# A change to a kernel

A Trainium2 kernel in raw Bass. Each change is traced through the code before it is run; then its result is given, and at the end why.

## The inputs

From the reference program:

~~~python
kernel_name = 'mk_seq_preln_d1_jaxref_r8_11cc29'
~~~

The reference program's inputs, by name, type and shape:

~~~text
L0_attn_x: float32 [4, 256, 512]
L0_attn_in_proj_w: float32 [18560, 512]
L0_attn_conv_w: float32 [10240, 1, 4]
L0_attn_conv_b: float32 [10240]
L0_attn_dt_bias: float32 [128]
L0_attn_A_log: float32 [128]
L0_attn_D: float32 [128]
L0_attn_norm_w: float32 [8192]
L0_attn_out_proj_w: float32 [512, 8192]
L0_ffn_w1: float32 [1792, 512]
L0_ffn_w1_scale: float32 [14, 4]
L0_ffn_w3: float32 [1792, 512]
L0_ffn_w3_scale: float32 [14, 4]
L0_ffn_w2: float32 [512, 1792]
L0_ffn_w2_scale: float32 [4, 14]
~~~

## The kernel

This version passes the check below. Parts that the changes do not touch are left out, as marked.

~~~python
from contextlib import ExitStack
import concourse.bass as bass
from concourse import mybir
F32 = mybir.dt.float32
F32R = mybir.dt.float32r
BF16 = mybir.dt.bfloat16
ALU = mybir.AluOpType
ACT = mybir.ActivationFunctionType
AX = mybir.AxisListType.X
P = 128
B, S, HID = 4, 256, 512
H, HD, N, G, K = 128, 64, 128, 8, 4
INTER = H * HD
TOK = B * S
HALF = TOK // 2
TT = TOK // P
KD = HID // P
TILES = INTER // P
TPG = TILES // G
PAR = K + 3
FF = 1792
FC = 256
NFC = FF // FC
QB = 128
FP8_MAX = 448.0
# ... lines 26 to 31 stand in the diff
    def at(self, g, j, n):
        return g * (TPG * self.step + self.win) + j * self.step + (self.start + n)
    def window(self, g, n):
        return g * (TPG * self.step + self.win) + (TPG * self.step + self.start + n)
def over_tiles(eng, step, window):
    with eng.Fori(0, G - 1) as g:
        with eng.Fori(0, TPG // 2 - 1) as p:
            step(g, 2 * p, 0, True, True, True)
# ... lines 40 to 49 left out
BLOCKS = [(t, kk) for t in range(TT) for kk in range(2)]
LAST_BLOCKS = [(0, 0), (1, 0), (2, 0), (0, 1), (1, 1), (2, 1)] + BLOCKS[6:]
# ... lines 52 to 70 left out
def mamba_ffn(nc, x, win, wdt, par, parbc, dt_bias, a_log, wout, w1, w3, w2, s1, s3, s2, out):
    rows = nc.dram_tensor("rows", (H, 2, PARTS, B, P), BF16, kind="Internal").ap()
    faded = nc.dram_tensor("faded", (H, HALF), F32, kind="Internal").ap()
    with ExitStack() as ctx:
        def sb(name, shape, dt=F32):
            return ctx.enter_context(nc.sbuf_tensor(name, shape, dt))
        def sem(name):
            return ctx.enter_context(nc.semaphore(name))
        xhi = sb("xhi", [P, KD, TOK], F32R)
        xlo = sb("xlo", [P, KD, TOK], F32R)
        gated = sb("gated", [P, TPG, TOK])
        resid = sb("resid", [P, TT, HID])
        wo_hi = sb("wo_hi", [P, TPG, HID], F32R)
        wo_lo = sb("wo_lo", [P, TPG, HID], F32R)
        wo_raw = sb("wo_raw", [P, HID])
        w_raw = sb("w_raw", [P, 2, HID])
        w_hi = sb("w_hi", [P, 2, 2, HID], F32R)
        w_lo = sb("w_lo", [P, 2, 2, HID], F32R)
# ... lines 89 to 91 left out
        hs = sb("hs", [P, 2, TOK])
        gate = sb("gate", [P, 2, TOK])
# ... lines 94 to 103 left out
        after, bias_bc, nega_bc, after_back = [sq[:, i * P:(i + 1) * P] for i in range(4)]
        sums = [hs[:, 1, i * P:(i + 1) * P] for i in range(2)]
# ... lines 106 to 114 left out
        rstd = sb("rstd", [P, TT])
        minus_half = sb("minus_half", [P, TT])
        rg = sb("rg", [P, TT])
        qs, qr = [fade_s[:, i, 0:2 * KD].rearrange("p (a n) -> p a n", a=2) for i in range(2)]
        flat = gated[:, :, :].rearrange("p a f -> p (a f)")
        xn = flat[:, 0:2 * HID].rearrange("p (a f) -> p a f", a=2)
        pre = [flat[:, i * TOK:(i + 1) * TOK] for i in range(TPG)]
        dtv, dte, dtu, dtl, dtq, dta = pre[1:7]
        wdt_raw = pre[7][:, 0:HID]
        dt_heads = xdt[:, :, :].rearrange("p t f -> p (t f)")
        acum, rem = dtv, dtu
        parts = flat[:, 4 * TOK:6 * TOK].bitcast(BF16)[:, 0:PARTS * TOK].rearrange("p (k f) -> p k f", k=PARTS)
# ... lines 127 to 146 left out
        ypair = ctx.enter_context(nc.psum_tensor("y", [P, 2 * HALF], F32))
        ybank = [ypair[:, 0:HALF], ypair[:, HALF:2 * HALF]]
        misc, trb = decay[1][:, 0:HALF], decay[1][:, HALF:2 * HALF]
        xbank = proj + diff
        nbank = [trb, misc]
        bc_banks = ((diff, proj), (proj, diff))
        def turned_round(ap, h):
            ap = ap.rearrange("p (c l) -> p c l", l=P)
            return ap[:, :, ::-1] if h else ap
        s_x = [sem(f"x{t}_loaded") for t in range(TT)]
        s_par = sem("params_loaded")
        s_wdt = sem("wdt_loaded")
        s_ffs = sem("ffn_scales_loaded")
        s_const = sem("consts_made")
        s_marks = sem("batch_marks_copied")
# ... lines 162 to 168 stand in the diff
        s_held_p = sem("held_pool")
        s_dtp = sem("dt_projected")
        s_dtc = sem("dt_copied")
        s_dtt = sem("dt_transposed")
        s_dtv = sem("dt_biased")
        s_abs = sem("softplus_abs")
        s_th = sem("softplus_tanh")
        s_exp = sem("softplus_exp")
# ... lines 177 to 182 left out
        s_cumread = sem("cumulative_sums_read")
        s_part = [sem(f"exact_part{k}") for k in range(PARTS)]
        s_rest = [sem(f"rest_of_parts{k}") for k in range(2)]
# ... lines 186 to 195 left out
        upper = Tally(sem("w_upper"), 6, 2, 2)
        ready = Tally(sem("proj_ready"), 8, 4, 4)
# ... lines 198 to 200 left out
        tanh = Tally(sem("tanh_done"), 8, 4, 4)
        silu = Tally(sem("silu_done"), 6, 2, 4)
        turned = Tally(sem("hs_transposed"), 0, 1)
# ... lines 204 to 242 left out
        def halves(t, h):
            return t[:, h * HALF:(h + 1) * HALF]
        def turned_to(n, t):
            return diff[t % 2] if n is n2 else xbank[t % 4]
        def out_bank(t, nxt):
            return ybank[t % 2] if nxt or t > 2 else (proj[0], proj[1], diff[1])[t]
        def tokens(t, kk):
            ap = gated[:, 4 * kk:4 * kk + 4, t * P:(t + 1) * P]
# ... lines 251 to 254 left out
        def _(sp):
            for t in range(0, TT, 2):
                sp.dma_start(resid[:, t, :], x[t * P:(t + 1) * P, :]).then_inc(s_x[t], 16)
            sp.dma_start(wdt_raw, wdt).then_inc(s_wdt, 16)
            sp.dma_start(bias_bc, dt_bias.partition_broadcast(P)).then_inc(s_par, 16)
            def load_pair(n, before):
                for i in range(2):
                    if before is not None:
                        sp.wait_ge(split.sem, before + (i - 1))
                    sp.dma_start(w_raw[:, i, :], win[n, i, :, :]).then_inc(s_raw[i], 16)
            for k, n in enumerate((1, 0, 2)):
                load_pair(n, 2 * k if k else None)
            def load_rows(t, par_):
                for z in range(2):
                    for head in range(2):
                        first = 32 * (2 * z + head)
                        src = rows[bass.ds(2 * t + head, 1), z, :, :, :]
                        sp.dma_start(row_r[first:first + PARTS, par_, :], src.rearrange("a k b l -> (a k) (b l)"))\
                            .then_inc(s_rowq[par_], 16)
                        sp.dma_start(row_l[first + PARTS:first + PARTS + PARTS * B, par_, :],
                                     src.rearrange("a k b l -> (a k b) l")).then_inc(s_rowq[par_], 16)
            def load_fade(t):
                for head in range(2):
                    sp.dma_start(fade_l[:, head, :], faded[bass.ds(2 * t + head, 1), :]
                                 .rearrange("a f -> (a f)").partition_broadcast(P)).then_inc(s_fade, 16)
            sp.wait_ge(s_const, 12)
            for q in range(1, 4):
                sp.dma_start(row_r[32 * q + PARTS:32 * q + PARTS + PARTS * B, :, :],
                             row_r[PARTS:PARTS + PARTS * B, :, :]).then_inc(s_marks, 16)
            for k in range(PARTS):
# ... lines 285 to 291 stand in the diff
                        .then_inc(s_rows, 16)
            sp.wait_ge(s_rows, 32 * PARTS)
            load_rows(0, 0)
            sp.wait_ge(s_faded, 16)
            load_fade(0)
            def step(g, j, par_, nxt, nxt2, ahead):
                if nxt2:
                    load_pair(9 * g + j + 3, split.at(g, j, 0))
                sp.wait_ge(wolo.sem, wolo.at(g, j, 0))
                sp.dma_start(wo_raw[:, :], wout[TPG * g + j, :, :]).then_inc(woraw.sem, 16)
                if nxt:
                    sp.wait_ge(dready.sem, dready.at(g, j, 0))
                    load_rows(TPG * g + j + 1, 1 - par_)
                    sp.wait_ge(pdone.sem, pdone.at(g, j, 1))
# ... lines 306 to 309 left out
            over_tiles(sp, step, window)
            sp.wait_ge(yready.sem, yready.window(G - 1, 0))
            sp.wait_ge(mdone.sem, mdone.window(G - 1, 0))
            def load_ffn(c, first):
                for w, src in enumerate((w1, w3, w2)):
                    if not first:
                        sp.wait_ge(f_hid, 3 * c + w - 2)
                        sp.wait_ge(f_lod, 3 * c + w - 2)
                    sp.dma_start(f_raw[w], src[c, :, :].rearrange("p (k f) -> p k f", k=f_raw[w].shape[1]))\
                        .then_inc(f_ld[w], 16)
            sp.dma_start(s1_sb[:, :, :, :], s1.partition_broadcast(P)).then_inc(s_ffs, 16)
            sp.dma_start(s3_sb[:, :, :, :], s3.partition_broadcast(P)).then_inc(s_ffs, 16)
            sp.dma_start(s2_sb[:, :, :, :], s2.partition_broadcast(P)).then_inc(s_ffs, 16)
            load_ffn(0, True)
            with sp.Fori(1, NFC) as c:
                load_ffn(c, False)
            for t in range(TT):
                sp.wait_ge(f_acc, TT * (NFC - 1) + t + 3)
                sp.dma_start(out[t * P:(t + 1) * P, :], resid[:, t, :]).then_inc(s_out, 16)
            sp.wait_ge(s_out, 16 * TT)
        @block.gpsimd
        def _(pool):
            e = nc.gpsimd
            pool.sem_inc(gdone.sem, 2)
            pool.sem_inc(sacc.sem, 2)
            pool.sem_inc(glo.sem, 2)
            pool.sem_inc(wolo.sem, 1)
            e.memset(ident[:, :], 0.0).then_inc(s_const, 1)
            e.memset(hs[:, 1, 0:2 * P], 1.0).then_inc(s_const, 1)
# ... lines 339 to 362 left out
            e.tensor_copy(upto[:, :, :], hs[:, 1, 0:2 * P].rearrange("p (z l) -> p z l", z=2)).then_inc(s_sums, 1)
            def roots(n, nmv, at, first, count):
                pool.wait_ge(s_mv, nmv)
                cols = slice(first, first + count)
                e.tensor_scalar(rstd[:, cols], mv[:, cols, 1:2].rearrange("p t a -> p (t a)"), EPS, None, ALU.add)\
                    .then_inc(n["var"], 1)
                pool.wait_ge(n["var"], at)
                e.tensor_tensor(rstd[:, cols], rstd[:, cols], minus_half[:, cols], ALU.pow).then_inc(n["rstd"], 1)
# ... lines 371 to 374 left out
            e.tensor_tensor(wo_lo[:, 0, :], wdt_raw, wo_hi[:, 0, :].bitcast(F32), ALU.subtract)\
                .then_inc(s_wdt_split, 1)
            def split_piece(slot, i, parts):
                pool.wait_ge(upper.sem, parts + (i + 1))
                e.tensor_tensor(w_lo[:, slot, i, :], w_raw[:, i, :],
                                w_hi[:, slot, i, :].bitcast(F32), ALU.subtract).then_inc(split.sem, 1)
            def split_pair(slot, parts):
                for i in range(2):
# ... lines 383 to 393 stand in the diff
                pool.wait_ge(cbd.sem, cbd.at(g, 0, 0))
                pool.wait_ge(yready.sem, yready.at(g, j, 0))
                e.tensor_tensor(M[:, 4:6, :], fade_l[:, :, :], cb[:, 1:2, :].broadcast_to([P, 2, HALF]), ALU.mult)\
                    .then_inc(pdone.sem, 1)
            weigh_past(0, 0)
            def lower(g, i, nxt):
                t, kk = (BLOCKS if nxt else LAST_BLOCKS)[i]
# ... lines 401 to 408 left out
                e.tensor_tensor(g_lo[:, i % 2, :, :], tokens(t, kk), g_hi[:, i % 2, :, :].bitcast(F32), ALU.subtract)\
                    .then_inc(glo.sem, 1)
            def step(g, j, par_, nxt, nxt2, ahead):
# ... lines 412 to 414 left out
                e.tensor_tensor(wo_lo[:, bass.ds(j, 1), :].rearrange("p a f -> p (a f)"), wo_raw[:, :],
                                wo_hi[:, bass.ds(j, 1), :].rearrange("p a f -> p (a f)").bitcast(F32),
                                ALU.subtract).then_inc(wolo.sem, 1)
                if not nxt2:
                    lower(g, 0 if nxt else 2, False)
                if nxt:
                    pool.wait_ge(ghi.sem, ghi.at(g, 0, 0))
                    pool.wait_ge(glo.sem, glo.at(g, 0, 0))
                    for h in range(2):
                        pool.wait_ge(ysum.sem, ysum.at(g, j, h + 1))
                        pool.wait_ge(taken.sem, taken.at(g, j, 0))
                        e.tensor_tensor(gated[:, bass.ds(j, 1), h * HALF:(h + 1) * HALF],
                                        hs[:, par_:par_ + 1, h * HALF:(h + 1) * HALF],
                                        gate[:, par_:par_ + 1, h * HALF:(h + 1) * HALF], ALU.mult)\
# ... lines 429 to 431 left out
                if nxt and not nxt2:
                    lower(g, 1, False)
                pool.wait_ge(zeroed.sem, zeroed.at(g, 0, 0))
                for h in range(2):
                    square = sq[:, :]
                    if nxt2:
                        pool.wait_ge(gdone.sem, gdone.at(g, j, h + 1))
                        pool.wait_ge(sacc.sem, sacc.at(g, j, h))
                        pool.sem_inc(s_held_p)
                        one = gated[:, bass.ds(j, 1), h * HALF:(h + 1) * HALF].rearrange("p a f -> p (a f)")
                        e.tensor_tensor(square, one, one, ALU.mult).then_inc(sqs.sem, 1)
                    else:
                        square = halves(gate[:, par_, :], h)
                        pool.wait_ge(sacc.sem, sacc.at(g, j, h))
                    pool.wait_ge(sqs.sem, sqs.at(g, j, h + 1))
                    total = turned_round(halves(sqacc, h), 0)
                    e.tensor_tensor(total, total, turned_round(square, h), ALU.add)\
                        .then_inc(sacc.sem, 1)
            def window(g, nxt):
# ... lines 451 to 455 left out
                for i in range(0 if nxt else 4, 16):
                    lower(g, i, nxt)
# ... lines 458 to 461 left out
                    if not nxt:
                        if i == 5 or (i > 5 and i % 2 == 0):
                            done = i // 2 - 2
                            roots(n2, TT + done + 1, done + 1, done, 1)
# ... lines 466 to 473 left out
                if not nxt:
                    roots(n2, 2 * TT - 1, TT - 1, TT - 2, 1)
# ... lines 476 to 478 left out
                    roots(n2, 2 * TT, TT, TT - 1, 1)
            def dequantise(c, w):
                sc = (s1_sb, s3_sb, s2_sb)[w]
                pool.wait_ge(f_ld[w], 16 * c + 16)
                if w < 2:
                    raw = f_raw[w].rearrange("p k (n f) -> p n k f", n=2)
                    scale = sc[:, bass.ds(c, 1), :, :].rearrange("p a n k -> p (a n) k")
                else:
                    raw = f_raw[w].rearrange("p k (n f) -> p k n f", n=4)
                    scale = sc[:, bass.ds(c, 1), :, :].rearrange("p a k n -> p (a k) n")
                shape = list(raw.shape)
                e.tensor_tensor(raw, raw, scale.unsqueeze(3).broadcast_to(shape), ALU.mult).then_inc(f_deq, 1)
            def ffn_lower(c, par_, w):
                pool.wait_ge(f_hid, 3 * c + w + 1)
                e.tensor_tensor(f_split(up_lo, down_lo, par_, w), f_raw[w],
                                f_split(up_hi, down_hi, par_, w).bitcast(F32), ALU.subtract).then_inc(f_lod, 1)
# ... lines 495 to 505 left out
        def _(act):
            e = nc.scalar
            act.sem_inc(ghi.sem, 1)
            for t in range(1, TT, 2):
                act.dma_start(resid[:, t, :], x[t * P:(t + 1) * P, :]).then_inc(s_x[t], 16)
            act.dma_start(nega_bc, a_log.partition_broadcast(P)).then_inc(s_par, 16)
            act.dma_start(par_sb[:, :, :], par).then_inc(s_par, 16)
            act.dma_start(parbc_sb[:, :, :, :], parbc).then_inc(s_par, 16)
            def x_upper(n, t):
# ... lines 515 to 520 stand in the diff
                    e.copy(w_hi[:, slot, i, :], w_raw[:, i, :]).then_inc(upper.sem, 1)
            act.wait_ge(s_wdt, 16)
            e.copy(wo_hi[:, 0, :], wdt_raw).then_inc(s_wdt_split, 1)
            for t in range(TT):
                x_upper(n1, t)
            upper_pair(1, 0)
            for h in range(2):
                act.wait_ge(s_dtp, h + 1)
                e.copy(turned_round(halves(dt_heads, h), 0), turned_round(ybank[h][:, :], h)).then_inc(s_dtc, 1)
            upper_pair(0, 1)
            def tap3(h, weights, nready, vfree, banks=proj):
# ... lines 532 to 535 left out
                act.sem_inc(s_held_a)
                e.activation(v[:, h, :], banks[h][:, :], ACT.Identity, bias=weights(K), scale=weights(K - 1))\
# ... lines 538 to 542 left out
            def hs_tanh(dst, h, ntaken):
                act.wait_ge(taken.sem, ntaken)
                e.activation(turned_round(halves(dst, h), 0), turned_round(v[:, h, :], h), ACT.Tanh)\
                    .then_inc(tanh.sem, 1)
            def gate_tanh(dst, h, nready, banks=proj):
                act.wait_ge(ready.sem, nready)
                e.activation(turned_round(halves(dst, h), 0), turned_round(banks[h][:, :], h), ACT.Tanh, scale=0.5)\
                    .then_inc(tanh.sem, 1)
# ... lines 551 to 553 left out
            e.activation(dtq, dte, ACT.Tanh, scale=0.5).then_inc(s_th, 1)
            act.wait_ge(s_th, 1)
            e.activation(dte, dte, ACT.Exp, scale=-1.0).then_inc(s_exp, 1)
# ... lines 557 to 560 left out
            tap3(1, w, 2, None, bc_banks[0][0])
            act.wait_ge(s_par, 64)
            e.activation(nega_bc, nega_bc, ACT.Exp).then_inc(s_expa, 1)
            hs_tanh(bc[:, 0, :], 0, 1)
            act.wait_ge(s_cum, 1)
            for h in range(2):
                e.copy(halves(acum, h), ybank[h][:, :]).then_inc(s_cumread, 1)
            hs_tanh(bc[:, 0, :], 1, 2)
# ... lines 569 to 576 stand in the diff
                    .then_inc(s_fade_l, 1)
# ... lines 578 to 588 stand in the diff
            tap3(1, w, 6, 4, diff)
# ... lines 590 to 598 stand in the diff
                    tap3(h, w, r0 + 2 * i + h + 1, s0 + 2 * i + h - 1, bc_banks[1][i])
                for h in range(2):
                    if h and between:
                        between()
                    hs_tanh(bc[:, i, :], h, k0 + 2 * i + h + 1)
            def bounded(g, j, z):
                act.wait_ge(dready.sem, dready.at(g, j, z + 1))
                e.activation(decay[z][:, :], decay[z][:, :], ACT.Relu, scale=-1.0).then_inc(dbound.sem, 1)
            def exponential(g, j, z):
                act.wait_ge(dbound.sem, dbound.at(g, j, z + 1))
                e.activation(decay[z][:, :], decay[z][:, :], ACT.Exp, scale=-1.0).then_inc(edone.sem, 1)
# ... lines 610 to 615 left out
            def g_upper(g, i, nxt):
                t, kk = (BLOCKS if nxt else LAST_BLOCKS)[i]
# ... lines 618 to 623 left out
                e.copy(g_hi[:, i % 2, :, :], tokens(t, kk)).then_inc(ghi.sem, 1)
            def step(g, j, par_, nxt, nxt2, ahead):
# ... lines 626 to 633 left out
                e.activation(wo_raw[:, :], wo_raw[:, :], ACT.Copy,
                             scale=par_sb[:, bass.ds(TPG * g + j, 1), K + 2:K + 3].rearrange("p a b -> p (a b)"))\
# ... lines 636 to 639 left out
                e.copy(wo_hi[:, bass.ds(j, 1), :].rearrange("p a f -> p (a f)"), wo_raw[:, :])\
# ... lines 641 to 644 left out
                if nxt:
                    act.wait_ge(gdone.sem, gdone.at(g, j, 0))
                    hs_tanh(hs[:, 1 - par_, :], 0, taken.at(g, j, 1))
                if ahead:
                    bounded(g, j + 1, 0)
                if nxt:
                    hs_tanh(hs[:, 1 - par_, :], 1, taken.at(g, j, 2))
                if ahead:
                    bounded(g, j + 1, 1)
                if nxt:
                    gate_tanh(gate[:, 1 - par_, :], 0, ready.at(g, j, 3))
# ... lines 656 to 658 left out
                if nxt:
                    gate_tanh(gate[:, 1 - par_, :], 1, ready.at(g, j, 4))
                if not nxt2:
                    for h in range(2):
                        act.wait_ge(gdone.sem, gdone.at(g, j, h + 1))
                        e.activation(halves(gate[:, par_, :], h), gated[:, bass.ds(j, 1), h * HALF:(h + 1) * HALF]
# ... lines 665 to 667 left out
            def window(g, nxt):
# ... lines 669 to 675 left out
                            lambda: g_upper(g, 2, nxt))
                for i in range(3 if nxt else 4, 16):
                    g_upper(g, i, nxt)
                    if i == 7 and nxt:
                        upper_pair(1, 9 * g + 11)
                    if not nxt:
                        if i in (6, 10):
                            weights_upper(0, 0, i // 8)
# ... lines 684 to 689 stand in the diff
                if not nxt:
                    x_upper(n2, TT - 3)
            def tanh_half(c, t):
                act.wait_ge(f_gu, TT * c + t + 1)
                act.wait_ge(f_h, TT * c + t + 1)
                e.activation(fh[:, t % 2, :], proj[t % 2][:, 0:FC], ACT.Tanh, scale=0.5).then_inc(f_th, 1)
            def weights_upper(c, par_, w):
                act.wait_ge(f_deq, 3 * c + w + 1)
                e.copy(f_split(up_hi, down_hi, par_, w), f_raw[w]).then_inc(f_hid, 1)
# ... lines 699 to 702 left out
            def chunk(c, par_, nxt, first):
                def h_upper(t):
                    act.wait_ge(f_tr, TT * c + t + 3)
                    act.wait_ge(f_y, TT * c + t + 1)
                    e.copy(ht_hi[:, t % 2, :, :], diff[t % 2][:, 0:FC].rearrange("p (a f) -> p a f", a=2))\
                        .then_inc(f_hth, 1)
                for t in range(TT):
                    early = not nxt and t == TT - 2 or first and t == 0
                    if early and not first:
                        h_upper(t)
                    if t < TT - 1:
                        tanh_half(c, t + 1)
                    elif nxt:
# ... lines 716 to 721 stand in the diff
                        weights_upper(c + 1, 1 - par_, t // 2)
                    if first and t in (1, 2):
# ... lines 724 to 729 stand in the diff
            e = nc.tensor
            def three(o, hi_l, lo_l, hi_r, lo_r, first, last):
                e.matmul(o, hi_l, hi_r, start=first, stop=False)
                e.matmul(o, hi_l, lo_r, start=False, stop=False)
                return e.matmul(o, lo_l, hi_r, start=False, stop=last)
            CUM_AFTER = 3
            pe.sem_inc(gused.sem, 2)
            pe.sem_inc(f_tr, 2)
            pe.sem_inc(f_y, 2)
            def turn_x(n, t, src):
                pe.wait_ge(n["x"], t + 1)
                ring = 2 if n is n2 else 4
                if t >= ring:
                    pe.wait_ge(n["lower"], t - ring + 1)
                for k in range(KD):
                    mm = e.transpose(turned_to(n, t)[:, k * P:(k + 1) * P], src[:, k * P:(k + 1) * P], ident[:, :])
                mm.then_inc(n["turned"], 1)
            def dt_project(h, k):
                mm = three(ybank[h][:, :], wo_hi[:, 0, k * P:(k + 1) * P], wo_lo[:, 0, k * P:(k + 1) * P],
                           xhi[:, k, h * HALF:(h + 1) * HALF], xlo[:, k, h * HALF:(h + 1) * HALF],
                           k == 0, k == KD - 1)
                if k == KD - 1:
                    mm.then_inc(s_dtp, 1)
            pe.wait_ge(s_const, 7)
            for t in range(TT - 2):
                turn_x(n1, t, xn[:, t % 2, :])
            pe.wait_ge(s_wdt_split, 2)
            pe.wait_ge(n1["lower"], TT // 2)
            dt_project(0, 0)
            turn_x(n1, TT - 2, xn[:, 0, :])
            dt_project(0, 1)
            turn_x(n1, TT - 1, xn[:, 1, :])
            dt_project(0, 2)
            dt_project(0, 3)
            pe.wait_ge(n1["lower"], TT)
            for k in range(KD):
                dt_project(1, k)
            def project(slot, piece, h, nsplit, nfree, banks=proj):
# ... lines 768 to 770 left out
                for k in range(KD):
                    mm = three(banks[h][:, :], w_hi[:, slot, piece, k * P:(k + 1) * P],
                               w_lo[:, slot, piece, k * P:(k + 1) * P],
                               xhi[:, k, h * HALF:(h + 1) * HALF], xlo[:, k, h * HALF:(h + 1) * HALF],
                               k == 0, k == KD - 1)
                mm.then_inc(ready.sem, 1)
            def first_unit(n):
                pair, piece, h = n // 4, (n // 2) % 2, n % 2
                free = (None, None, None, None, 1, 2, None, None)[n]
                project(1 - pair, piece, h, 2 * pair + piece + 1, free, ((diff, proj), (diff, ybank))[pair][piece])
# ... lines 781 to 787 left out
            for n in range(CUM_AFTER + 1):
                first_unit(n)
            pe.wait_ge(s_dta, 1)
            pe.wait_ge(s_sums, 3)
            for c in range(TT):
                mm = e.matmul(ybank[c // 4][:, (c % 4) * P:(c % 4 + 1) * P], dta[:, c * P:(c + 1) * P],
# ... lines 794 to 799 left out
            def cbs(nsilu, first_own, past):
                pe.wait_ge(silu.sem, nsilu)
                for b in range(B):
                    first, second = 2 * b * P, (2 * b + 1) * P
                    cols = slice(b * P, (b + 1) * P)
                    e.matmul(first_own[:, cols], bc[:, 0, first:first + P], bc[:, 1, first:first + P], start=True, stop=True)
                    e.matmul(past[:, cols], bc[:, 0, first:first + P], bc[:, 1, second:second + P], start=True, stop=True)
                    mm = e.matmul(misc[:, cols], bc[:, 0, second:second + P], bc[:, 1, second:second + P], start=True, stop=True)
                mm.then_inc(cbr.sem, 1)
            for n in range(CUM_AFTER + 1, 6):
                first_unit(n)
# ... lines 811 to 820 stand in the diff
                pe.wait_ge(s_rowq[par_], (TPG * 64) * g + 64 * j + (128 - 64 * par_))
                pe.wait_ge(cbd.sem, cbd.at(g, 0, 0))
                for z in range(2):
                    for head in range(2):
                        first = 32 * (2 * z + head)
                        mm = e.matmul(decay[z][:, head * HALF:(head + 1) * HALF],
                                      row_l[first:first + PARTS + PARTS * B, par_, :],
# ... lines 828 to 832 left out
            def out_block(g, i, nxt):
                t, kk = (BLOCKS if nxt else LAST_BLOCKS)[i]
# ... lines 835 to 844 left out
                if kk == 0 and t >= (2 if nxt else 5):
                    pe.wait_ge(oadded.sem, oadded.window(g, t - 1))
                for k in range(4):
                    first, last = kk == 0 and k == 0, kk == 1 and k == 3
                    kt = 4 * kk + k
# ... lines 850 to 853 left out
            def step(g, j, par_, nxt, nxt2, ahead):
                t = hs[:, par_, :]
                def turn():
# ... lines 857 to 861 left out
                    mm.then_inc(turned.sem, 1)
                def unit(n):
                    project(1 - par_, n // 2, n % 2, split.at(g, j, n // 2 - 1), taken.at(g, j, n - 1))
                def y():
# ... lines 866 to 868 left out
                    def block(b, z, head, rows, part, inputs, slot, start, stop):
                        first, width = part
                        at = (b % 2) * S + z * P + first
                        return e.matmul(ybank[b // 2][head * HD:(head + 1) * HD, at:at + width],
# ... lines 873 to 875 left out
                    every, whole, low, high = slice(0, P), (0, P), (0, HD), (HD, HD)
# ... lines 877 to 883 left out
                    for b in range(B // 2):
                        for z in range(2):
                            final = b == 1 and z == 1
                            for other in range(2):
                                for head in range(2):
                                    mm = block(b + 2 * other, z, head, slice(other * HD, (other + 1) * HD),
# ... lines 890 to 906 left out
            def gate_up(c, par_, t, first):
                pe.wait_ge(f_lod, 3 * c + 2)
                pe.wait_ge(f_h, TT * c + t + 1)
                if first:
                    pe.wait_ge(n2["lower"], t + 1)
                for k in range(KD):
                    mm = three(proj[t % 2][:, :],
                               xhi[:, k, t * P:(t + 1) * P], xlo[:, k, t * P:(t + 1) * P],
                               up_hi[par_][:, k, :], up_lo[par_][:, k, :], k == 0, k == KD - 1)
                mm.then_inc(f_gu, 1)
            def window(g, nxt):
# ... lines 918 to 934 left out
                for i in range(0 if nxt else 1, 16):
                    t, kk = (BLOCKS if nxt else LAST_BLOCKS)[i]
                    out_block(g, i, nxt)
                    if i == 2 and not nxt:
                        variances()
                    if i == 14 and not nxt:
                        gate_up(0, 0, 0, True)
# ... lines 942 to 950 stand in the diff
            def down(c, par_, t):
                pe.wait_ge(f_lod, 3 * c + 3)
                pe.wait_ge(f_htl, TT * c + t + 3)
                pe.wait_ge(f_acc, TT * c + t + 1)
                for k in range(2):
                    mm = three(ybank[t % 2][:, :], ht_hi[:, t % 2, k, :], ht_lo[:, t % 2, k, :],
                               down_hi[par_][:, k, :], down_lo[par_][:, k, :],
                               k == 0, k == 1)
                mm.then_inc(f_y, 1)
            def chunk(c, par_, nxt, first):
                for t in range(TT):
# ... lines 962 to 970 left out
                    if first and t in (1, 2):
                        pe.wait_ge(f_htl, t + 2)
                        turn_x(n2, TT - 3 + t, hs[:, (TT - 3 + t) % 2, 0:HID])
                    pe.wait_ge(f_h, TT * c + t + 3)
                    pe.wait_ge(f_htl, TT * c + t + 1)
                    if first and t < 4:
                        pe.wait_ge(n2["lower"], t + 5)
# ... lines 978 to 986 left out
        def _(dve):
            e = nc.vector
            links = [0]
            def link(ins):
                ins.then_inc(s_dve, 1)
                links[0] += 1
                dve.wait_ge(s_dve, links[0])
            dve.sem_inc(ysum.sem, 2)
            dve.sem_inc(oadded.sem, 2)
            dve.sem_inc(f_h, 2)
            dve.sem_inc(f_htl, 2)
            dve.sem_inc(f_acc, 2)
# ... lines 999 to 1001 left out
            def normalise(dst, t):
                return e.tensor_scalar(dst, resid[:, t, :], mv[:, t, 0:1], rstd[:, t:t + 1],
                                       ALU.subtract, ALU.mult)
            def x_lower(n, t):
                dve.wait_ge(n["upper"], t + 1)
                cols = slice(t * P, (t + 1) * P)
                e.tensor_tensor(xlo[:, :, cols], turned_to(n, t)[:, :].rearrange("p (k f) -> p k f", k=KD),
                                xhi[:, :, cols].bitcast(F32), ALU.subtract).then_inc(n["lower"], 1)
# ... lines 1010 to 1012 left out
            for t in range(TT):
                if t % 4 == 0:
                    dve.wait_ge(n1["rstd"], t // 4 + 1)
                if t >= 2:
                    dve.wait_ge(n1["turned"], t - 1)
                normalise(xn[:, t % 2, :], t).then_inc(n1["x"], 1)
                if t >= 2:
                    x_lower(n1, t - 2)
            x_lower(n1, TT - 2)
            x_lower(n1, TT - 1)
# ... lines 1023 to 1040 left out
            def hs_silu(dst, h, ntanh):
                dve.wait_ge(tanh.sem, ntanh)
                kept = turned_round(halves(dst, h), 0)
                e.scalar_tensor_tensor(kept, kept, 1.0, turned_round(v[:, h, :], h), ALU.add, ALU.mult)\
                    .then_inc(silu.sem, 1)
            def gate_silu(dst, h, ntanh, banks=proj):
                dve.wait_ge(tanh.sem, ntanh)
                kept = turned_round(halves(dst, h), 0)
                e.scalar_tensor_tensor(kept, kept, 1.0, turned_round(banks[h][:, :], h), ALU.add, ALU.mult)\
                    .then_inc(taken.sem, 1)
            def bc_tile(g, i, t0, c0, k0, banks):
# ... lines 1052 to 1054 left out
                for h in range(2):
                    hs_silu(bc[:, i, :], h, k0 + 2 * i + h + 1)
            dt_turned = (trb, misc)
            for h in range(2):
                dve.wait_ge(s_dtt, h + 1)
                e.tensor_tensor(halves(dtv, h).rearrange("p (t f) -> p t f", t=4),
# ... lines 1061 to 1065 left out
            link(e.scalar_tensor_tensor(dte, dtu, -1.0, dte, ALU.add, ALU.subtract))
# ... lines 1067 to 1079 left out
            for h in range(2):
                hs_silu(bc[:, 0, :], h, h + 1)
# ... lines 1082 to 1084 left out
            for h in range(2):
                dve.wait_ge(tanh.sem, h + 3)
                e.scalar_tensor_tensor(turned_round(halves(bc[:, 1, :], h), 0),
# ... lines 1088 to 1092 left out
            def cbs_kept(ncb, banks):
                dve.wait_ge(cbr.sem, ncb)
                dve.wait_ge(s_sums, 4)
                mask = upto[:, :, :].unsqueeze(2).broadcast_to([P, 2, 2, P])
                for kind, src in enumerate((banks[0], banks[1], misc)):
                    if kind == 1:
                        ins = e.tensor_copy(cb[:, kind, :], src[:, :])
                    else:
                        ins = e.tensor_tensor(cb[:, kind, :].rearrange("p (a b f) -> p a b f", a=2, b=2),
                                              src[:, :].rearrange("p (a b f) -> p a b f", a=2, b=2), mask, ALU.mult)
# ... lines 1103 to 1111 stand in the diff
                .then_inc(s_fade_dt, 1)
            def weigh_own(g, j, z):
                dve.wait_ge(edone.sem, edone.at(g, j, z + 1))
                dve.wait_ge(yready.sem, yready.at(g, j, 0))
                e.tensor_tensor(M[:, 2 * z:2 * z + 2, :], decay[z][:, :].rearrange("p (a f) -> p a f", a=2),
                                cb[:, 2 * z:2 * z + 1, :].broadcast_to([P, 2, HALF]), ALU.mult)\
                    .then_inc(mdone.sem, 1)
            weigh_own(0, 0, 0)
            weigh_own(0, 0, 1)
            dve.wait_ge(s_fade_dt, 1)
            def step(g, j, par_, nxt, nxt2, ahead):
                t = TPG * g + j
                y = hs[:, par_, :]
                def times_dt():
                    dve.wait_ge(turned.sem, turned.at(g, j, 1))
                    dve.wait_ge(yready.sem, yready.at(g, j, 0))
                    src = ypair[:, :].rearrange("p (c a f) -> p c a f", c=TT, a=2)
                    scale = dt[:, :, bass.ds(2 * t, 2)].unsqueeze(3).broadcast_to([P, TT, 2, HD])
                    e.tensor_tensor(xdt[:, :, :].rearrange("p c (a f) -> p c a f", a=2), src, scale, ALU.mult)\
                        .then_inc(xdts.sem, 1)
                    src = ypair[:, :].rearrange("p (b z a f) -> p z b a f", b=B, z=2, a=2)[:, 0, :, :, :]
                    scale = fade_s[:, :, bass.ds(2 * t, 2)].unsqueeze(3).broadcast_to([P, B, 2, HD])
                    e.tensor_tensor(xfade[:, :, :].rearrange("p b (a f) -> p b a f", a=2), src, scale, ALU.mult)\
# ... lines 1135 to 1137 left out
                if not nxt:
                    gate_silu(gate[:, par_, :], 1, tanh.at(g, j, 0))
                    dve.wait_ge(ghi.sem, ghi.at(g, 0, 0))
                    dve.wait_ge(glo.sem, glo.at(g, 0, 0))
                if nxt:
                    conv_rest(0, w, tap.at(g, j, 1), convs.at(g, j, 0))
                    conv_rest(1, w, tap.at(g, j, 2), convs.at(g, j, 2),
                              lambda: hs_silu(hs[:, 1 - par_, :], 0, tanh.at(g, j, 1)))
                own = tile_weights(t)
                for h in range(2):
                    dve.wait_ge(yready.sem, yready.at(g, j, h + 1))
                    e.scalar_tensor_tensor(halves(y, h) if nxt else ybank[h][:, :], halves(y, h), own(K + 1),
                                           ybank[h][:, :], ALU.mult, ALU.add).then_inc(ysum.sem, 1)
                    if not nxt:
                        dve.wait_ge(ysum.sem, ysum.at(g, j, h + 1))
                        dve.wait_ge(taken.sem, taken.at(g, j, 0))
                        e.tensor_tensor(gated[:, bass.ds(j, 1), h * HALF:(h + 1) * HALF],
                                        ybank[h][:, :].unsqueeze(1),
                                        gate[:, par_:par_ + 1, h * HALF:(h + 1) * HALF], ALU.mult)\
                            .then_inc(gdone.sem, 1)
                if not nxt:
# ... lines 1159 to 1162 left out
                    e.tensor_tensor(g_lo[:, 1, :, :], gated[:, 4 * kk3:4 * kk3 + 4, t3 * P:(t3 + 1) * P],
                                    g_hi[:, 1, :, :].bitcast(F32), ALU.subtract).then_inc(glo.sem, 1)
                if nxt:
                    hs_silu(hs[:, 1 - par_, :], 1, tanh.at(g, j, 2))
                    gate_silu(gate[:, 1 - par_, :], 0, tanh.at(g, j, 3))
# ... lines 1168 to 1170 left out
                if nxt2:
                    gate_silu(gate[:, 1 - par_, :], 1, tanh.at(g, j, 4))
            def window(g, nxt):
# ... lines 1174 to 1183 left out
                for t in range(TT):
                    done = (BLOCKS if nxt else LAST_BLOCKS).index((t, 1)) + 1
                    dve.wait_ge(gused.sem, gused.window(g, done))
                    dve.wait_ge(oadded.sem, oadded.window(g, t - 1))
                    e.scalar_tensor_tensor(resid[:, t, :], out_bank(t, nxt)[:, :], rg[:, t:t + 1],
                                           resid[:, t, :],
                                           ALU.mult, ALU.add).then_inc(oadded.sem, 1)
                    if t == 3 and nxt:
                        cbs_kept(cbr.window(g, 1), diff)
# ... lines 1193 to 1204 stand in the diff
                    weigh_own(g + 1, 0, 0)
                    weigh_own(g + 1, 0, 1)
                if not nxt:
# ... lines 1208 to 1215 stand in the diff
            def reciprocals(t, src, peak, blocks, link):
                q = qs[:, t % 2, 0:blocks]
                link(e.tensor_reduce(peak, src.rearrange("p (n f) -> p n f", n=blocks), AX, ALU.max,
                                     apply_absolute_value=True))
                link(e.tensor_scalar(q, peak, 1.0 / FP8_MAX, 1e-12, ALU.mult, ALU.add))
                link(e.reciprocal(qr[:, t % 2, 0:blocks], q))
            def requantise(dst, src, t, blocks):
                for n in range(blocks):
                    cols = slice(n * QB, (n + 1) * QB)
                    ins = e.tensor_scalar(dst[:, cols], src[:, cols], qr[:, t % 2, n:n + 1], qs[:, t % 2, n:n + 1],
# ... lines 1226 to 1232 stand in the diff
                    made[0] += 1
# ... lines 1234 to 1239 stand in the diff
                reciprocals(t, h, proj[t % 2][:, 0:2], 2, chain)
                dve.wait_ge(f_tr, n + 1)
                requantise(fh[:, 2 + t % 2, :], h, t, 2).then_inc(f_h, 1)
                assert made[0] == CHAIN
            over_tiles(dve, step, window)
            def add_y(c, t):
                dve.wait_ge(f_y, TT * c + t + 3)
                dve.wait_ge(f_acc, TT * c + t + 2)
                e.tensor_tensor(resid[:, t, :], resid[:, t, :], ybank[t % 2][:, :], ALU.add).then_inc(f_acc, 1)
            def chunk(c, par_, nxt, first):
                def h_lower(t):
                    dve.wait_ge(f_hth, TT * c + t + 1)
                    e.tensor_tensor(ht_lo[:, t % 2, :, :], diff[t % 2][:, 0:FC].rearrange("p (a f) -> p a f", a=2),
                                    ht_hi[:, t % 2, :, :].bitcast(F32), ALU.subtract).then_inc(f_htl, 1)
                for t in range(TT):
                    early = not nxt and t == TT - 2
# ... lines 1256 to 1262 stand in the diff
                        x_lower(n2, TT - 3 + t)
                    if not early:
                        h_lower(t)
                    if first and t == 0:
                        second_norm(TT - 1)
                    if t:
                        add_y(c, t - 1)
# ... lines 1270 to 1274 left out
def kernel(**inputs):
# ... lines 1276 to 1280 left out
    x = a["attn_x"].reshape(TOK, HID)
    w = a["attn_in_proj_w"].reshape(-1, P, KD, P).transpose(0, 3, 2, 1).reshape(-1, P, HID)
    gate, hs, bm, cm = w[:TILES], w[TILES:2 * TILES], w[2 * TILES:2 * TILES + G], w[2 * TILES + G:2 * TILES + 2 * G]
    order = [_np.stack([hs[0], gate[0]]), _np.stack([bm[0], cm[0]])]
    for t in range(1, TILES):
        order.append(_np.stack([hs[t], gate[t]]))
# ... lines 1287 to 1295 left out
    up = [a[f"ffn_{n}"].reshape(NFC, FC, KD, P).transpose(0, 3, 2, 1).reshape(NFC, P, KD * FC) for n in ("w1", "w3")]
    down = a["ffn_w2"].reshape(HID, NFC, FC // P, P).transpose(1, 3, 2, 0).reshape(NFC, P, FC // P * HID)
    ordered = {
        "x": x, "win": _np.stack(order), "wdt": w[-1], "par": par, "parbc": parbc,
        "dt_bias": a["attn_dt_bias"], "a_log": a["attn_A_log"],
        "wout": a["attn_out_proj_w"].T.reshape(TILES, P, HID),
        "w1": up[0], "w3": up[1], "w2": down,
        "s1": a["ffn_w1_scale"].reshape(NFC, FC // QB, KD), "s3": a["ffn_w3_scale"].reshape(NFC, FC // QB, KD),
        "s2": a["ffn_w2_scale"].T.reshape(NFC, FC // QB, HID // QB),
# ... lines 1305 to 1311 left out
    args.append(nc.dram_tensor("out_0", (TOK, HID), _mybir.dt.float32, kind="ExternalOutput").ap())
    mamba_ffn(nc, *args)
    r = _run(nc, [arrays], core_ids=[0])
    return r.results[0]["out_0"].reshape(B, S, HID)
~~~

## The check

Each version is built for the chip and then run in the instruction-level simulator with its race detector on. The run must end, and the outputs must be finite and agree with the reference within bounds. A version can fail by a data race, a semaphore race, a deadlock, NaN or inf, wrong values, a read of memory that it has not written, or a refusal by the build. The simulator fills memory that was never written with NaN and refuses most reads of bytes that still belong to an earlier tile.

## Change 1, to the kernel above

~~~diff
--- before.py
+++ after.py
@@ -26,6 +26,7 @@
 EPS = 1e-5
 OWN = 2
 PARTS = 3
+FIRST_BY_SCALAR = TT - 3
 class Tally:
     def __init__(self, sem, start, step, window=0):
         self.sem, self.start, self.step, self.win = sem, start, step, window
@@ -162,7 +163,7 @@
         s_sums = sem("sums_made")
         s_wdt_split = sem("wdt_split")
         n1 = {k: sem(f"norm1_{k}") for k in ("var", "rstd", "x", "turned", "upper", "lower")}
-        n2 = {k: sem(f"norm2_{k}") for k in ("var", "rstd", "x", "turned", "upper", "lower")}
+        n2 = {k: sem(f"norm2_{k}") for k in ("var", "rstd", "maxima", "scaled", "x", "turned", "upper", "lower")}
         s_dve = sem("vector_chain")
         s_mv = sem("moments")
         s_held_a = sem("held_scalar")
@@ -285,7 +286,7 @@
                 if k == PARTS - 1:
                     sp.wait_ge(s_fade_l, 2)
                     sp.dma_start(faded, faded_sb).then_inc(s_faded, 16)
-                sp.wait_ge(s_part[k], 1)
+                sp.wait_ge(s_part[k], 2)
                 for z in range(2):
                     sp.dma_start(rows[:, z, k, :, :],
                                  parts[:, k, :].rearrange("h (b z l) -> h z b l", b=B, z=2)[:, z, :, :])\
@@ -383,11 +384,15 @@
                     split_piece(slot, i, parts)
             split_pair(1, 0)
             split_pair(0, 2)
-            pool.wait_ge(s_part[0], 1)
-            e.tensor_tensor(rem, acum, parts[:, 0, :], ALU.subtract).then_inc(s_rest[0], 1)
-            pool.wait_ge(s_rest[0], 1)
-            pool.wait_ge(s_part[1], 1)
-            e.tensor_tensor(parts[:, 2, :], rem, parts[:, 1, :], ALU.subtract).then_inc(s_part[2], 1)
+            for h in range(2):
+                pool.wait_ge(s_part[0], h + 1)
+                e.tensor_tensor(halves(rem, h), halves(acum, h), halves(parts[:, 0, :], h), ALU.subtract)\
+                    .then_inc(s_rest[0], 1)
+            for h in range(2):
+                pool.wait_ge(s_rest[0], h + 1)
+                pool.wait_ge(s_part[1], h + 1)
+                e.tensor_tensor(halves(parts[:, 2, :], h), halves(rem, h), halves(parts[:, 1, :], h), ALU.subtract)\
+                    .then_inc(s_part[2], 1)
             split_pair(1, 4)
             def weigh_past(g, j):
                 pool.wait_ge(s_fade, (32 * TPG) * g + 32 * j + 32)
@@ -515,6 +520,18 @@
                 act.wait_ge(n["turned"], t + 1)
                 e.copy(xhi[:, :, t * P:(t + 1) * P],
                        turned_to(n, t)[:, :].rearrange("p (k f) -> p k f", k=KD)).then_inc(n["upper"], 1)
+            def requantise_norm(t):
+                act.wait_ge(n2["maxima"], t - FIRST_BY_SCALAR + 1)
+                act.wait_ge(n2["turned"], t - 1)
+                for n in range(KD):
+                    cols = slice(n * QB, (n + 1) * QB)
+                    e.activation(nbank[t % 2][:, cols], nbank[t % 2][:, cols], ACT.Copy, scale=qr[:, t % 2, n:n + 1])\
+                        .then_inc(n2["scaled"], 1)
+                for n in range(KD):
+                    cols = slice(n * QB, (n + 1) * QB)
+                    act.wait_ge(n2["scaled"], KD * (t - FIRST_BY_SCALAR) + n + 1)
+                    ins = e.activation(hs[:, t % 2, cols], nbank[t % 2][:, cols], ACT.Copy, scale=qs[:, t % 2, n:n + 1])
+                ins.then_inc(n2["x"], 1)
             def upper_pair(slot, n):
                 for i in range(2):
                     act.wait_ge(s_raw[i], 16 * n + 16)
@@ -569,8 +586,9 @@
             w = bc_weights(0, 1)
             tap3(0, w, 3, 1, bc_banks[0][1])
             tap3(1, w, 4, 2, bc_banks[0][1])
-            act.wait_ge(s_cumread, 2)
-            e.copy(parts[:, 0, :], acum).then_inc(s_part[0], 1)
+            for h in range(2):
+                act.wait_ge(s_cumread, h + 1)
+                e.copy(halves(parts[:, 0, :], h), halves(acum, h)).then_inc(s_part[0], 1)
             for h in range(2):
                 e.activation(faded_sb[:, h * 2 * P:(h + 1) * 2 * P].rearrange("p (b l) -> p b l", b=2),
                              ybank[h][:, :].rearrange("p (b z l) -> p z b l", b=2, z=2)[:, 1, :, :], ACT.Exp)\
@@ -578,11 +596,14 @@
             def c_tanh(h, ntaken):
                 act.wait_ge(taken.sem, ntaken)
                 e.activation(bc_banks[0][1][h][:, :], v[:, h, :], ACT.Tanh).then_inc(tanh.sem, 1)
+            def second_part(h):
+                act.wait_ge(s_rest[0], h + 1)
+                e.copy(halves(parts[:, 1, :], h), halves(rem, h)).then_inc(s_part[1], 1)
+            second_part(0)
             c_tanh(0, 3)
+            second_part(1)
             act.wait_ge(s_cum, 2)
             e.activation(fade_s[:, :, :].rearrange("p b h -> p (b h)"), misc[:, :], ACT.Exp).then_inc(s_fade_s, 1)
-            act.wait_ge(s_rest[0], 1)
-            e.copy(parts[:, 1, :], rem).then_inc(s_part[1], 1)
             c_tanh(1, 4)
             w = tile_weights(0)
             tap3(0, w, 5, 3, diff)
@@ -590,9 +611,9 @@
             act.wait_ge(ready.sem, 4)
             upper_pair(1, 2)
             gate_tanh(gate[:, 0, :], 0, 7, ybank)
-            gate_tanh(gate[:, 0, :], 1, 8, ybank)
             hs_tanh(hs[:, 0, :], 0, 5)
             hs_tanh(hs[:, 0, :], 1, 6)
+            gate_tanh(gate[:, 0, :], 1, 8, ybank)
             def bc_tile(g, i, r0, k0, s0, between=None):
                 w = bc_weights(g, i)
                 for h in range(2):
@@ -684,6 +705,7 @@
                         if i >= 7 and i % 2:
                             x_upper(n2, (i - 7) // 2)
                         if i == 15:
+                            requantise_norm(TT - 3)
                             tanh_half(0, 0)
                 if nxt:
                     decays(g + 1, 0)
@@ -716,6 +738,7 @@
                         tanh_half(c + 1, 0)
                     if early and first:
                         h_upper(t)
+                        requantise_norm(TT - 2)
                     if nxt and t in (0, 2, 4):
                         if t == 4:
                             act.wait_ge(f_y, TT * c + 2)
@@ -724,6 +747,8 @@
                         x_upper(n2, TT - 3 + t)
                     if not early:
                         h_upper(t)
+                    if first and t == 1:
+                        requantise_norm(TT - 1)
             over_chunks(act, chunk)
         @block.tensor
         def _(pe):
@@ -811,10 +836,10 @@
             pe.wait_ge(s_cumread, 2)
             pe.wait_ge(s_fade_l, 2)
             first_unit(6)
-            first_unit(7)
             pe.wait_ge(taken.sem, 4)
             pe.wait_ge(s_fade_s, 1)
             cbs(4, *proj)
+            first_unit(7)
             pe.wait_ge(taken.sem, 6)
             def exponents(g, j, par_):
                 pe.wait_ge(mdone.sem, mdone.at(g, j, 0))
@@ -942,9 +967,9 @@
                     if i == 9 and nxt:
                         pe.wait_ge(rdone.sem, rdone.window(g, 1))
                         cbs(silu.window(g, 4), *diff)
-                    if not nxt and (i == 6 or i > 6 and kk):
-                        done = 0 if i == 6 else t - 2
-                        turn_x(n2, done, hs[:, done % 2, 0:HID])
+                    if not nxt and i > 6 and kk:
+                        for done in (0, 1) if i == 7 else (t - 2,):
+                            turn_x(n2, done, hs[:, done % 2, 0:HID])
                     if i == 13 and nxt:
                         exponents(g + 1, 0, 0)
             over_pairs(pe, step, window)
@@ -1103,9 +1128,9 @@
                     ins.then_inc(cbd.sem, 1)
             cbs_kept(1, proj)
             gate_silu(gate[:, 0, :], 0, 5, ybank)
-            gate_silu(gate[:, 0, :], 1, 6, ybank)
+            gate_silu(gate[:, 0, :], 1, 8, ybank)
             for h in range(2):
-                hs_silu(hs[:, 0, :], h, h + 7)
+                hs_silu(hs[:, 0, :], h, h + 6)
             dve.wait_ge(s_fade_s, 1)
             e.tensor_tensor(fade_s[:, :, :], fade_s[:, :, :],
                             dt[:, :, :].rearrange("p (b z) h -> p z b h", z=2)[:, 0, :, :], ALU.mult)\
@@ -1193,12 +1218,12 @@
                     if not nxt:
                         dve.wait_ge(oadded.sem, oadded.window(g, t + 1))
                         moments(t)
+                        if t >= 3:
+                            x_lower(n2, t - 3)
                         if t == 0:
                             dve.wait_ge(gdone.sem, gdone.window(g, 0))
                         else:
                             second_norm(t - 1)
-                        if t >= 3:
-                            x_lower(n2, t - 3)
                         if t == TT - 2:
                             hidden(0, 0)
                 if nxt:
@@ -1208,8 +1233,13 @@
                     x_lower(n2, TT - 3)
             def second_norm(t):
                 dve.wait_ge(n2["rstd"], t + 1)
+                if t > FIRST_BY_SCALAR:
+                    dve.wait_ge(n2["x"], t)
                 link(normalise(nbank[t % 2][:, :], t))
                 reciprocals(t, nbank[t % 2][:, :], nbank[(t + 1) % 2][:, 0:KD], KD, link)
+                if t >= FIRST_BY_SCALAR:
+                    dve.sem_inc(n2["maxima"], 1)
+                    return
                 if t >= 2:
                     dve.wait_ge(n2["turned"], t - 1)
                 requantise(hs[:, t % 2, 0:HID], nbank[t % 2][:, :], t, KD).then_inc(n2["x"], 1)
@@ -1226,7 +1256,7 @@
                                           ALU.mult, ALU.mult)
                 return ins
             CHAIN = 5
-            def hidden(c, t):
+            def hidden(c, t, first=False):
                 n = TT * c + t
                 made = [0]
                 def chain(ins):
@@ -1234,6 +1264,8 @@
                     ins.then_inc(f_chain, 1)
                     dve.wait_ge(f_chain, CHAIN * n + made[0])
                 dve.wait_ge(f_th, n + 1)
+                if first and 1 <= t <= 3:
+                    dve.wait_ge(n2["x"], FIRST_BY_SCALAR + t)
                 g2, h = fh[:, t % 2, :], proj[t % 2][:, FC:2 * FC]
                 chain(e.scalar_tensor_tensor(g2, g2, 1.0, proj[t % 2][:, 0:FC], ALU.add, ALU.mult))
                 chain(e.scalar_tensor_tensor(h, g2, 0.5, h, ALU.mult, ALU.mult))
@@ -1256,7 +1288,7 @@
                     if early:
                         h_lower(t)
                     if t < TT - 1:
-                        hidden(c, t + 1)
+                        hidden(c, t + 1, first)
                     elif nxt:
                         hidden(c + 1, 0)
                     if first and t in (1, 2):
~~~

### Trace

1. The hunks in order.
 - `FIRST_BY_SCALAR = TT - 3` = 5, and two new semaphores, `maxima` and `scaled`, join `n2`.
 - SP waits `s_part[k]` for 2 rather than 1.
 - Pool makes `rem` and `parts[:, 2]` by halves.
 - ACT gains `requantise_norm(t)`, which scales `nbank[t % 2]` in place and then writes `hs`.
 - ACT makes `parts[:, 0]` and `parts[:, 1]` by halves. `second_part` moves around `c_tanh(0, 3)`.
 - ACT runs the first tile's second gate tanh after both hs tanhs.
 - Calls of `requantise_norm` are added for t = 5 (window, i == 15), 6 and 7 (first chunk).
 - PE moves `first_unit(7)` behind `cbs`, and `turn_x(n2, 0)` from i = 6 to i = 7.
 - DVE waits tanh 5, 8, 6, 7 in the prologue, and `x_lower` precedes `second_norm`.
 - `second_norm` stops early for t ≥ 5, and `hidden` gets a wait on `n2["x"]`.

2. Parts by halves. ACT increments `s_part[0]` twice, after `s_cumread` reaches 1 and 2. Pool writes `rem` half h at `s_part[0] >= h + 1`. `second_part(h)` waits `s_rest[0] >= h + 1`. Pool's third part waits both `s_rest[0]` and `s_part[1]` at h + 1. Each semaphore has one incrementing engine, so value 1 always means half 0. SP's wait of 2 covers all three k, since pool also increments `s_part[2]` twice. The regions are those used before, and acum half 0 is written only after `s_cum`. This closes.

3. Can `second_part` stall ACT? `second_part(0)` needs pool's first subtract, which needs `s_part[0] >= 1`, issued earlier on ACT. Pool's preceding `split_pair(0, 2)` needs `upper` at 3 and 4, given by `upper_pair(0, 1)` earlier still. `second_part(1)` needs `s_rest` = 2, hence `s_part[0]` = 2, also earlier. No cycle.

4. Prologue tanh counts. ACT's order is B 1, 2; C 3, 4; gate half 0 is 5; hs 6, 7; gate half 1 is 8. DVE waits 5 and 8 for the gates and `h + 6` = 6, 7 for hs. The counts match. `hs_tanh` waits `taken` 5 and 6, while the gate silus make 7 and 8. The conv lines are left out, but PE's unchanged `taken` 6 and the gate silus directly followed by `hs_silu` place the convs earlier on DVE.

5. `first_unit(7)` after `cbs`. It writes `ybank[1]` and makes `ready` 8. The preceding `s_cumread` 2 and `s_fade_l` 2 waits free that bank. `cbs` needs silu 4, taken 4 and `s_fade_s`; their ACT producers precede every `gate_tanh`, so nothing there needs unit 7. `cbs` writes proj and misc, unit 7 writes ybank, and `gate_tanh(1)` waits `ready` 8. DVE still finishes `gate_silu(1)` before `hs_silu`, so silu counts still imply both gate banks read. This closes.

6. Norm 2 in the window. In `LAST_BLOCKS`, i = 7 is (3, 1), 9 is (4, 1), and 15 is (7, 1). So PE turns 0 and 1 at i = 7, then 2, 3, 4, 5 at 9, 11, 13, 15, and 6 and 7 in the chunk.
 - First: `turn_x(1)` needs x = 2 from `second_norm(1)` at DVE t = 2, which needs six blocks. It writes `diff[1]`, which is `out_bank(2)`, already consumed in that same DVE iteration.
 - Middle: at i = 11 `turn_x(3)` needs x = 4 and lower 2, both from DVE t = 4, which needs ten blocks. `x_lower(1)` needs upper 2 from ACT i = 9, turned 2 from PE i = 7. It runs.
 - Last: `turn_x(5)` needs lower 4 (DVE t = 6) and x = 6 (ACT i = 15).

7. ACT at i = 15 runs `x_upper(4)` (turned 5, PE i = 13), then `requantise_norm(5)`. That needs maxima 1 and turned 4. DVE gives maxima at t = 6, inside `second_norm(5)`, ahead of `hidden(0, 0)`, which waits for `f_th` produced after the requantise. `x_lower(3)`, now in front, needs upper 4 from ACT i = 13. No wait points back.

8. DVE t = 7: `x_lower(4)` needs upper 5, given. `second_norm(6)` waits x ≥ 6. First chunk on ACT: `tanh_half(0, 1)`, `h_upper(0)`, `requantise_norm(6)` with maxima 2 and turned 5. `h_upper(0)` needs PE's transpose, which waits lower 5 and `f_h` 3, both produced in the window. DVE chunk t = 0: `hidden(0, 1)`, `h_lower(0)`, `second_norm(7)` waiting x ≥ 7. PE t = 1 turns 6 on x = 7, ACT's `x_upper(6)` follows, then `h_upper(1)` and `requantise_norm(7)` with maxima 3. PE t = 2 turns 7 on x = 8, `f_htl` 4. All are available in order. Lines 962 to 970 are left out; the printed waits allow it.

9. Does DVE overwrite `nbank` under ACT? `second_norm(t)` writes `nbank[t % 2]` and its peaks into `nbank[(t + 1) % 2]`, the bank ACT holds for t - 1. For t = 6 the wait is x ≥ 6 and for t = 7 x ≥ 7, each the end of the previous `requantise_norm`. For t = 5 the previous tile was handled by DVE itself. The PSUM page of the Trainium skill says two engines in one bank and quadrant collide whatever the columns, so DVE must be ordered after ACT here; `if t > FIRST_BY_SCALAR` puts a wait in front of both tiles.

10. `qs` and `qr` are shared with `hidden` by parity. `hidden(0, 0)` writes parity 0 while ACT handles t = 5, parity 1. `hidden(0, 1)` writes parity 1 after x ≥ 6. `second_norm(7)` follows it on DVE. `hidden(0, 2)` writes parity 0 after x ≥ 7, and `hidden(0, 3)` parity 1 after x ≥ 8. Every rewrite waits for ACT's read.

11. Two engines raise `n2["x"]`: DVE for 0..4, ACT for 5..7. ACT's first waits `maxima`, incremented after linked DVE instructions that follow tile 4's increment, so increments cannot swap. `hs[:, t % 2]` is rewritten after turned ≥ t - 1, the turn of t - 2. `scaled` waits 4(t - 5) + n + 1 match one increment per block and order the in-place result before its second read.

12. Legality and values. ScalarE may read and write fp32 PSUM, and a per-partition `scale` with `ACT.Copy` is already used for `wo_raw`. Multiplying by qr and then qs in two fp32 steps is the same arithmetic as the mult, mult it replaces.

13. No fault is found. The riskiest access is DVE's peaks written into the bank ACT is requantising, closed by `dve.wait_ge(n2["x"], t)`; next is the reuse of `qs` by `hidden`, closed by its new wait. The forecast is a pass, with residual risk in left-out lines.

Verdict before the run: it passes the check (chance of passing: 86 in 100).

### Result

The version passed the check. It also gave the right result on a Trainium2 chip.

## Why change 1 passed

A near version failed with a data race:

~~~text
PsumBankConflict: PSUM bank conflict (core 0): PE WRITE(y) and the earlier Activation READ(y) both use PSUM bank 7, partitions 0-31, and nothing orders them: the earlier instruction is Activation instruction #52 and engine PE is only synchronized with Activation instructions through #51.
Prior Instruction I-1676 : ACT Activation wait:S[proj_ready]>=8 out=[dt.float32@gate_set+512:[[2048, 128], [1, 512]]] in=[dt.float32@y_set+639:[[1024, 128], [128, 4], [-1, 128]], 0, 0.5, 0] func=ActivationFunctionType.Tanh  update:S[tanh_done]++1
[cut]
~~~

From that version to this one:

~~~diff
--- before.py
+++ after.py
@@ -1129,7 +1129,7 @@
             cbs_kept(1, proj)
             gate_silu(gate[:, 0, :], 0, 5, ybank)
+            gate_silu(gate[:, 0, :], 1, 8, ybank)
             for h in range(2):
                 hs_silu(hs[:, 0, :], h, h + 6)
-            gate_silu(gate[:, 0, :], 1, 8, ybank)
             dve.wait_ge(s_fade_s, 1)
             e.tensor_tensor(fade_s[:, :, :], fade_s[:, :, :],
~~~

On ACT the second gate tanh now comes last of the first tile: `gate_tanh(gate[:, 0, :], 1, 8, ybank)` is tanh 8, after the hs tanhs 6 and 7. It reads `ybank[1]`, and PE later writes `y` again. In the printed lines PE waits on no tanh count, so it hears of that read through DVE. The printed version keeps `gate_silu(gate[:, 0, :], 1, 8, ybank)` in front of the `hs_silu` loop, so DVE waits for tanh 8, and issues its own read of the bank, before the silu increments of `h + 6`.

The near version moved that one line behind the loop. Its last hs silu then knew only of tanh 7. The message agrees: PE is synchronised with Activation through #51, while #52, waiting `S[proj_ready]>=8` and updating `tanh_done`, reads from `y_set+639`, which is 512 + 127, the reversed second half. The PE write is likely the first step's `turn()`, whose lines are left out; the message names only `y`.

The rule, from message and PSUM page: two engines on one bank and quadrant need an order between them. Before the change ACT ran this tanh sixth, ahead of both hs tanhs, so any wait on them covered it. The near version on a chip: not run.

The trace in hindsight. Step 5 decided it: "DVE still finishes `gate_silu(1)` before `hs_silu`, so silu counts still imply both gate banks read" is the very order whose removal raced in the near version. Step 4's counts, 5 and 8 for the gates and 6, 7 for hs, stand when recounted. No step's conclusion is false here. One phrase in step 10 is wrong: `hidden(0, 0)` does not write parity 0 "while ACT handles t = 5", since it waits for `f_th`, which ACT makes after `requantise_norm(5)`, as step 7 says; the parities differ in any case.

Step 13 ranked the peaks in `nbank` as riskiest; the near run broke elsewhere, at the place step 5 had closed. Step 4 inferred where the left-out conv lines stand, step 5 took PE's silu wait in `turn()` from unprinted lines, and step 8 allowed for lines 962 to 970. The pass in the simulator and the right result on the chip settle these for this version.

To carry over. When a PSUM read moves later on one engine, check that the semaphore the bank's next writer waits on is still incremented behind a wait for that read, including when the order passes through a third engine's issue order.
